# Four attention, time-mixing and MLP layers over a 32×64×256 batch

A Trainium2 kernel in Tile, and a series of changes to it. Each change is traced through the code, then its result is given.

Activations stay feature-major in SBUF as four groups of 512 tokens, `xs[g]`, with the context in `cs[g]`, and each layer updates `xs[g]` in place. The per-group bodies of layers 0, 1, 3 and of layer 2's attention are Python generators; `interleave` traces at most two of them at a time, one segment per turn. TensorE does the projections, transposes and reductions by matrix into PSUM banks of tags `b1` and `b2`, and VectorE, ScalarE and GpSimd do normalisation, softmax, recurrences and activations in SBUF. Each layer opens its own PSUM and SBUF pools with `with` and closes them at its end, while `cp`, `xp`, `wp` and `lp` stay open throughout. The framework derives waits from the tiles that instructions read and write, and a tile waits for a slot of its tag at its first write.

## The kernel

This version passes the check below.

~~~python
import math
from contextlib import ExitStack, contextmanager
import concourse.bass as bass
import concourse.tile as tile
from concourse import mybir
from concourse._compat import with_exitstack
F32 = mybir.dt.float32
U8 = mybir.dt.uint8
AF = mybir.ActivationFunctionType
ALU = mybir.AluOpType
AX = mybir.AxisListType
P = 128
B, S, D = 32, 64, 256
NT = B * S
G = 4
GT = NT // G
GB = B // G
NC = D // P
EPS = 1e-05
FMAX = 3.4028234663852886e38
WSLOT = 2048
C_ID, C_ONES, C_HB, C_HB8, C_SEL, C_GAT, C_M0, C_M1 = 0, 128, 256, 384, 512, 1536, 2560, 2561
C_N = 2562
VECS = [
    ("L0_xattn_ln1_s", 2), ("L0_xattn_ln1_b", 2), ("L0_xattn_b_qkv", 6), ("L0_xattn_b_ao", 2),
    ("L0_xattn_ln2_s", 2), ("L0_xattn_ln2_b", 2), ("L0_xattn_b_q", 2), ("L0_xattn_b_kv", 4),
    ("L0_xattn_b_co", 2), ("L0_xattn_ln3_s", 2), ("L0_xattn_ln3_b", 2), ("L0_xattn_b1", 8),
    ("L0_xattn_b2", 2),
    ("L1_xattn_ln1_w", 2), ("L1_xattn_ln1_b", 2), ("L1_xattn_ln2_w", 2), ("L1_xattn_ln2_b", 2),
    ("L1_xattn_maa_x", 2), ("L1_xattn_maa_stack", 10), ("L1_xattn_time_decay", 2),
    ("L1_xattn_u", 2), ("L1_xattn_gn_w", 2), ("L1_xattn_gn_b", 2), ("L1_xattn_ffn_maa_k", 2),
    ("L1_xattn_ffn_maa_r", 2),
    ("L2_xattn_ln1_scale", 2), ("L2_xattn_ln1_offset", 2), ("L2_xattn_bq1", 16),
    ("L2_xattn_bk1", 16), ("L2_xattn_bo1", 2), ("L2_xattn_bias_k1", 16), ("L2_xattn_bias_v1", 16),
    ("L2_xattn_ln2_scale", 2), ("L2_xattn_ln2_offset", 2), ("L2_xattn_bq2", 16),
    ("L2_xattn_bk2", 16), ("L2_xattn_bo2", 2), ("L2_xattn_bias_k2", 16), ("L2_xattn_bias_v2", 16),
    ("L2_xattn_ln_mlp_scale", 2), ("L2_xattn_ln_mlp_offset", 2), ("L2_xattn_b_fc1", 8),
    ("L2_xattn_b_fc2", 2),
    ("L3_xattn_ln1_w", 2), ("L3_xattn_ln1_b", 2), ("L3_xattn_q_b", 2), ("L3_xattn_k_b", 2),
    ("L3_xattn_v_b", 2), ("L3_xattn_cproj_b", 2), ("L3_xattn_ln2_w", 2), ("L3_xattn_ln2_b", 2),
    ("L3_xattn_fc_b", 8), ("L3_xattn_proj_b", 2),
]
VAT, _n = {}, 0
for _name, _c in VECS:
    VAT[_name] = _n
    _n += _c
NV = _n
L0A, L0B, L0C, L0D, L1A, L1B, L1C, L2A = 0, 1, 2, 3, 4, 5, 6, 7
L2F1, L2F2, L3A, L3B, L3C, NSLOT = 23, 24, 25, 26, 27, 28
@with_exitstack
def kernel_body(
    ctx: ExitStack,
    tc: tile.TileContext,
    xT: bass.AP,
    cT: bass.AP,
    s0: bass.AP,
    m_self: bass.AP,
    m_cross: bass.AP,
    m_key: bass.AP,
    vecs: bass.AP,
    vrow: bass.AP,
    wts: bass.AP,
    cst: bass.AP,
    out: bass.AP,
    upto: int = 4,
):
    nc = tc.nc
    V, A, PL, PE = nc.vector, nc.scalar, nc.gpsimd, nc.tensor
    cp = ctx.enter_context(tc.tile_pool(name="cp", bufs=1))
    xp = ctx.enter_context(tc.tile_pool(name="xp", bufs=1))
    wp = ctx.enter_context(tc.tile_pool(name="wp", bufs=5))
    lp = ctx.enter_context(tc.tile_pool(name="lp", bufs=2))
    psum = {}
    @contextmanager
    def psum_banks(single, double):
        n = f"{single}{len(psum)}"
        with (
            tc.tile_pool(name=f"b1_{n}", bufs=single, space=bass.MemoryType.PSUM) as psum[1],
            tc.tile_pool(name=f"b2_{n}", bufs=double, space=bass.MemoryType.PSUM) as psum[2],
        ):
            yield
    def bank(name):
        return psum[1].tile([P, 512], F32, tag="b1", name=name)
    def banks(name):
        return psum[2].tile([P, 2, 512], F32, tag="b2", name=name)
    ct = cp.tile([P, C_N], F32, name="ct")
    nc.sync.dma_start(ct[:, :C_SEL], cst[:, :C_SEL])
    nc.sync.dma_start(ct[:, C_SEL:], cst[:, C_SEL:])
    vt = cp.tile([P, NV], F32, name="vt")
    nc.sync.dma_start(vt, vecs)
    eps = cp.tile([P, 1], F32, name="eps")
    V.memset(eps, EPS)
    ident = ct[:, C_ID : C_ID + P]
    ones = ct[:, C_ONES : C_ONES + P]
    hb = ct[:, C_HB : C_HB + P]
    hb8 = ct[:, C_HB8 : C_HB8 + P]
    m0 = ct[:, C_M0 : C_M0 + 1]
    m1 = ct[:, C_M1 : C_M1 + 1]
    def vec(name, i=0):
        at = VAT[name] + i
        return vt[:, at : at + 1]
    xs, cs = [], []
    for g in range(G):
        xg = xp.tile([P, NC, GT], F32, name=f"x{g}")
        nc.sync.dma_start(xg, xT[:, g])
        xs.append(xg)
        if g == 0:
            w_first = wp.tile([P, WSLOT], F32, tag="w", name="w_first")
            nc.sync.dma_start(w_first, wts[L0A])
    for g in range(G):
        cg = xp.tile([P, NC, GT], F32, name=f"c{g}")
        nc.gpsimd.dma_start(cg, cT[:, g])
        cs.append(cg)
    def slot(i):
        if i == L0A:
            return w_first
        w = wp.tile([P, WSLOT], F32, tag="w", name=f"w{i}")
        nc.sync.dma_start(w, wts[i])
        return w
    def linear(ps, w, at, n, m, y, k=NC, cols=P):
        for kc in range(k):
            o = at + kc * n + m * P
            PE.matmul(ps, w[:, o : o + cols], y[:, kc, :], start=(kc == 0), stop=(kc == k - 1))
    def norm(xg, mat, wname, bname, pool, nm, shared=True, y=None):
        xc = pool.tile([P, NC, GT], F32, tag="n_xc", name=f"xc_{nm}")
        sq = pool.tile([P, NC, GT], F32, tag="n_sq", name=f"sq_{nm}")
        if y is None:
            y = pool.tile([P, NC, GT], F32, tag="n_y", name=f"y_{nm}")
        if shared:
            mp = bank(f"mp_{nm}")
            for c in range(NC):
                PE.matmul(mp, mat, xg[:, c, :], start=(c == 0), stop=(c == NC - 1))
            V.tensor_tensor(xc, xg, mp.unsqueeze(1).to_broadcast([P, NC, GT]), ALU.subtract)
            A.activation(sq, xc, AF.Square)
            vp = bank(f"vp_{nm}")
            for c in range(NC):
                PE.matmul(vp, mat, sq[:, c, :], start=(c == 0), stop=(c == NC - 1))
            rs = pool.tile([P, GT], F32, tag="n_rs", name=f"rs_{nm}")
            A.activation(rs, vp, AF.Sqrt, bias=eps)
            V.reciprocal(rs, rs)
            PL.tensor_tensor(y, xc, rs.unsqueeze(1).to_broadcast([P, NC, GT]), ALU.mult)
        else:
            mp = banks(f"mp_{nm}")
            for c in range(NC):
                PE.matmul(mp[:, c, :], mat, xg[:, c, :], start=True, stop=True)
            V.tensor_tensor(xc, xg, mp, ALU.subtract)
            A.activation(sq, xc, AF.Square)
            vp = banks(f"vp_{nm}")
            for c in range(NC):
                PE.matmul(vp[:, c, :], mat, sq[:, c, :], start=True, stop=True)
            A.activation(sq, vp, AF.Sqrt, bias=eps)
            V.reciprocal(sq, sq)
            PL.tensor_tensor(y, xc, sq, ALU.mult)
        for c in range(NC):
            V.tensor_scalar(y[:, c, :], y[:, c, :], vec(wname, c), vec(bname, c), ALU.mult, ALU.add)
        return y
    def softmax(s, src, n, keys, pool, nm, scale=1.0):
        mx = pool.tile([P, n], F32, tag="sm_mx", name=f"mx_{nm}")
        V.tensor_reduce(mx, src, AX.X, ALU.max)
        mb = mx
        if len(src.shape) == 4:
            mb = mx.rearrange("p (a b) -> p a b", a=src.shape[1])
        to = s
        if len(src.shape) == 4:
            to = s.rearrange("p (a b) k -> p a b k", a=src.shape[1])
        V.tensor_tensor(to, src, mb.unsqueeze(len(mb.shape)).to_broadcast(list(src.shape)), ALU.subtract)
        A.activation(s, s, AF.Exp, scale=scale)
        sm = pool.tile([P, n], F32, tag="sm_sum", name=f"sm_{nm}")
        V.tensor_reduce(sm, s, AX.X, ALU.add)
        V.reciprocal(sm, sm)
        return sm
    def interleave(parts, lag, most=2):
        parts, going, turn = list(parts), [], lag
        while parts or going:
            if parts and len(going) < most and (turn >= lag or not going):
                going.append(parts.pop(0))
                turn = 0
            turn += 1
            for p in list(going):
                if next(p, True):
                    going.remove(p)
    def transposed(p, pool, nm):
        tp = bank(f"tp_{nm}")
        for bp in range(4):
            PE.transpose(tp[:, bp * P : (bp + 1) * P], p[:, 2 * bp : 2 * bp + 2, :], ident)
        pt = pool.tile([P, 4, P], F32, tag="pt", name=f"pt_{nm}")
        A.copy(pt.rearrange("p a b -> p (a b)"), tp)
        return pt
    def attn16(g, yq, ykv, wq, wk, wv, bq, bk, bv, masked, pool, nm):
        qb = pool.tile([P, NC, GB, 2, S], F32, tag="qb", name=f"qb_{nm}")
        kT = pool.tile([P, NC, GT], F32, tag="kT", name=f"kT_{nm}")
        v = pool.tile([P, 4, D], F32, tag="v", name=f"v_{nm}")
        oT = pool.tile([P, NC, GT], F32, tag="oT", name=f"oT_{nm}")
        for c in range(NC):
            qp = bank(f"qp_{nm}_{c}")
            linear(qp, wq[0], wq[1], wq[2], wq[3] + c, yq)
            qv = qp.rearrange("p (b q) -> p b q", b=GB)
            V.tensor_scalar(qb[:, c, :, 0, :], qv, bq[c], m0, ALU.add, ALU.mult)
            V.tensor_scalar(qb[:, c, :, 1, :], qv, bq[c], m1, ALU.add, ALU.mult)
            kp = bank(f"kp_{nm}_{c}")
            linear(kp, wk[0], wk[1], wk[2], wk[3] + c, ykv)
            A.activation(kT[:, c, :], kp, AF.Identity, bias=bk[c])
            yield
        for h in range(2):
            vp = bank(f"vp_{nm}_{h}")
            for i in range(2):
                bp = 2 * h + i
                for kc in range(NC):
                    o = wv[1] + kc * wv[2] + wv[3] * P
                    PE.matmul(
                        vp[:, i * D : (i + 1) * D], ykv[:, kc, bp * P : (bp + 1) * P],
                        wv[0][:, o : o + D], start=(kc == 0), stop=(kc == NC - 1),
                    )
            A.copy(v[:, 2 * h : 2 * h + 2, :].rearrange("p a d -> p (a d)"), vp)
        yield
        def weights(pr):
            c, rows = pr // 4, slice(32 * (pr % 4), 32 * (pr % 4) + 32)
            sp = bank(f"sp_{nm}_{pr}")
            for b in range(GB):
                PE.matmul(
                    sp[:, b * S : (b + 1) * S], qb[rows, c, b, :, :],
                    kT[rows, c, b * S : (b + 1) * S], start=True, stop=True,
                )
            s = pool.tile([P, GB, S], F32, tag="s", name=f"s_{nm}_{pr}", bufs=6)
            masked(s, sp.rearrange("p (b k) -> p b k", b=GB))
            rc = softmax(s, s, GB, S, pool, f"{nm}_{pr}")
            PL.tensor_tensor(s, s, rc.unsqueeze(2).to_broadcast([P, GB, S]), ALU.mult)
            return s
        def gathered(pr, s, pv):
            rows = slice(32 * (pr % 4), 32 * (pr % 4) + 32)
            pt = transposed(s, pool, f"{nm}_{pr}")
            for b2 in range(2):
                half = slice(64 * b2, 64 * b2 + 64)
                for bp in range(4):
                    PE.matmul(
                        pv[rows, b2, bp * P : (bp + 1) * P], v[half, bp, 32 * pr : 32 * pr + 32],
                        pt[half, bp, :], start=True, stop=True,
                    )
        def own(c, pv):
            pvv = pv.rearrange("p a (b h q) -> p (a b) h q", h=2, q=S)
            t = pool.tile([P, GB, S], F32, tag="ot", name=f"ot_{nm}_{c}")
            V.tensor_scalar(t, pvv[:, :, 0, :], m0, bv[c], ALU.mult, ALU.add)
            ov = oT[:, c, :].rearrange("p (b a q) -> p b a q", a=2, q=S)
            for b2 in range(2):
                V.scalar_tensor_tensor(
                    ov[:, :, b2, :], pvv[:, 4 * b2 : 4 * b2 + 4, 1, :], m1,
                    t[:, 4 * b2 : 4 * b2 + 4, :], ALU.mult, ALU.add,
                )
        ahead = [weights(0), weights(1)]
        yield
        for pr in range(8):
            if pr + 2 < 8:
                ahead.append(weights(pr + 2))
            if pr % 4 == 0:
                pv = banks(f"pv_{nm}_{pr}")
            gathered(pr, ahead.pop(0), pv)
            if pr % 4 == 3:
                own(pr // 4, pv)
            yield
        return oT
    def add_linear(xg, w, at, n, y, k, bias, nm):
        for m in range(NC):
            ps = bank(f"al_{nm}_{m}")
            linear(ps, w, at, n, m, y, k)
            if bias is None:
                V.tensor_tensor(xg[:, m, :], ps, xg[:, m, :], ALU.add)
            else:
                V.scalar_tensor_tensor(xg[:, m, :], ps, bias[m], xg[:, m, :], ALU.add, ALU.add)
    def mlp(xg, y, w1, w2, b1, b2, func, pool, nm):
        h = pool.tile([P, 8, GT], F32, tag="hm", name=f"hm_{nm}", bufs=1)
        for m in range(8):
            ps = bank(f"h_{nm}_{m}")
            linear(ps, w1, 0, 1024, m, y)
            A.activation(h[:, m, :], ps, func, bias=vec(b1, m))
            if m % 2:
                yield
        add_linear(xg, w2, 0, D, h, 8, [vec(b2, 0), vec(b2, 1)], nm)
    def cols(name, at=0):
        return [vec(name, at), vec(name, at + 1)]
    with ExitStack() as st:
        st.enter_context(psum_banks(4, 2))
        kp0 = st.enter_context(tc.tile_pool(name="kp0", bufs=1))
        p0 = st.enter_context(tc.tile_pool(name="p0", bufs=2))
        ms = kp0.tile([P, S], F32, name="ms")
        mc = kp0.tile([P, B, S], F32, name="mc")
        for h in range(2):
            nc.scalar.dma_start(ms[64 * h : 64 * h + 64, :], m_self)
            nc.gpsimd.dma_start(mc[64 * h : 64 * h + 64, :, :], m_cross)
        ns = kp0.tile([P, S], F32, name="ns")
        V.tensor_scalar(ns, ms, 10000.0, -10000.0, ALU.mult, ALU.add)
        V.tensor_scalar_mul(ms, ms, 0.25)
        ncr = kp0.tile([P, B, S], F32, name="ncr")
        V.tensor_scalar(ncr, mc, 10000.0, -10000.0, ALU.mult, ALU.add)
        V.tensor_scalar_mul(mc, mc, 0.25)
        wa, wb, wc, wd = slot(L0A), slot(L0B), slot(L0C), slot(L0D)
        def layer0(g):
            xg = xs[g]
            def mask_self(s, sp):
                V.tensor_tensor(s, sp, ms.unsqueeze(1).to_broadcast([P, GB, S]), ALU.mult)
                PL.tensor_tensor(s, s, ns.unsqueeze(1).to_broadcast([P, GB, S]), ALU.add)
            def mask_cross(s, sp):
                V.tensor_tensor(s, sp, mc[:, g * GB : (g + 1) * GB, :], ALU.mult)
                PL.tensor_tensor(s, s, ncr[:, g * GB : (g + 1) * GB, :], ALU.add)
            y = norm(xg, ones, "L0_xattn_ln1_s", "L0_xattn_ln1_b", lp, f"a{g}")
            bn = "L0_xattn_b_qkv"
            o = yield from attn16(
                g, y, y, (wa, 0, 768, 0), (wa, 0, 768, 2), (wa, 0, 768, 4),
                cols(bn, 0), cols(bn, 2), cols(bn, 4), mask_self, p0, f"a{g}",
            )
            add_linear(xg, wa, 1536, D, o, NC, cols("L0_xattn_b_ao"), f"a{g}")
            yield
            y = norm(xg, ones, "L0_xattn_ln2_s", "L0_xattn_ln2_b", lp, f"b{g}")
            bn = "L0_xattn_b_kv"
            o = yield from attn16(
                g, y, cs[g], (wb, 0, D, 0), (wb, 512, 512, 0), (wb, 512, 512, 2),
                cols("L0_xattn_b_q"), cols(bn, 0), cols(bn, 2), mask_cross, p0, f"b{g}",
            )
            add_linear(xg, wb, 1536, D, o, NC, cols("L0_xattn_b_co"), f"b{g}")
            yield
            y = norm(xg, ones, "L0_xattn_ln3_s", "L0_xattn_ln3_b", lp, f"c{g}")
            yield from mlp(xg, y, wc, wd, "L0_xattn_b1", "L0_xattn_b2", AF.Gelu_apprx_tanh, p0, f"c{g}")
        interleave([layer0(g) for g in range(G)], 9)
    if upto < 2:
        for g in range(G):
            nc.sync.dma_start(out[:, g], xs[g])
        return
    def bt(ap):
        return ap.rearrange("p (b t) -> p b t", b=GB)
    def cbt(ap):
        return ap.rearrange("p c (b t) -> p (c b) t", b=GB)
    def shift(sx, xa, cg, t):
        sv, xv = cbt(sx), cbt(xa)
        PL.tensor_tensor(sv[:, :, 1:], xv[:, :, :-1], xv[:, :, 1:], ALU.subtract)
        PL.tensor_tensor(sv[:, :, 0:1], cbt(cg)[:, :, t : t + 1], xv[:, :, 0:1], ALU.subtract)
    with psum_banks(6, 1), tc.tile_pool(name="k1", bufs=1) as k1, tc.tile_pool(name="p1", bufs=2) as p1:
        s0t = k1.tile([P, NC, 8, B], F32, name="s0t")
        nc.scalar.dma_start(s0t, s0)
        wa, wb, wc = slot(L1A), slot(L1B), slot(L1C)
        def layer1(g):
            xg, cg = xs[g], cs[g]
            def big(tag, bufs=2):
                return p1.tile([P, NC, GT], F32, tag=tag, name=f"{tag}_{g}", bufs=bufs)
            xa = norm(xg, ones, "L1_xattn_ln1_w", "L1_xattn_ln1_b", lp, f"d{g}")
            sx = big("sx")
            shift(sx, xa, cg, 1)
            xx = big("xm", 4)
            for c in range(NC):
                V.scalar_tensor_tensor(
                    xx[:, c, :], sx[:, c, :], vec("L1_xattn_maa_x", c), xa[:, c, :], ALU.mult, ALU.add
                )
            t5 = p1.tile([P, GT], F32, tag="t5", name=f"t5_{g}")
            t5b = p1.tile([32, GT], F32, tag="t5b", name=f"t5b_{g}")
            ps = bank(f"t5p_{g}")
            linear(ps, wa, 0, 160, 0, xx)
            A.activation(t5, ps, AF.Tanh)
            ps = bank(f"t5bp_{g}")
            linear(ps[:32, :], wa, 0, 160, 1, xx, cols=32)
            A.activation(t5b, ps[:32, :], AF.Tanh)
            def mixed(f):
                xm = p1.tile([P, NC, GT], F32, tag="xm", name=f"xm_{g}_{f}", bufs=4)
                for c in range(NC):
                    mp = bank(f"mp_{g}_{f}_{c}")
                    if f < 4:
                        rows = slice(32 * f, 32 * f + 32)
                        PE.matmul(mp, wa[rows, 448 + c * P : 448 + (c + 1) * P], t5[rows, :], start=True, stop=True)
                    else:
                        PE.matmul(mp, wa[:32, 704 + c * P : 704 + (c + 1) * P], t5b, start=True, stop=True)
                    V.scalar_tensor_tensor(
                        xm[:, c, :], mp, vec("L1_xattn_maa_stack", 2 * f + c), sx[:, c, :], ALU.add, ALU.mult
                    )
                PL.tensor_tensor(xm, xm, xa, ALU.add)
                return xm
            yield
            xw = mixed(1)
            dw = p1.tile([64, GT], F32, tag="dw", name=f"dw_{g}")
            ps = bank(f"dwp_{g}")
            linear(ps[:64, :], wa, 320, 64, 0, xw, cols=64)
            A.activation(dw, ps[:64, :], AF.Tanh)
            ws = big("ws")
            PL.memset(cbt(ws)[:, :, 0:1], 0.0)
            for c in range(NC):
                ps = bank(f"wp_{g}_{c}")
                PE.matmul(ps, wa[:64, 960 + c * P : 960 + (c + 1) * P], dw, start=True, stop=True)
                e = p1.tile([P, GT], F32, tag="e", name=f"e_{g}_{c}", bufs=1)
                A.activation(e, ps, AF.Exp, bias=vec("L1_xattn_time_decay", c))
                A.activation(bt(ws[:, c, :])[:, :, 1:], bt(e)[:, :, :-1], AF.Exp, scale=-1.0)
            k, v, r, gt = big("k"), big("v"), big("r"), big("gt")
            yield
            xk = mixed(0)
            for c in range(NC):
                ps = bank(f"kp1_{g}_{c}")
                linear(ps, wb, 0, D, c, xk)
                A.copy(k[:, c, :], ps)
            yield
            xv = mixed(2)
            for c in range(NC):
                ps = bank(f"vp1_{g}_{c}")
                linear(ps, wb, 512, D, c, xv)
                A.copy(v[:, c, :], ps)
            yield
            xr = mixed(3)
            for c in range(NC):
                ps = bank(f"rp1_{g}_{c}")
                linear(ps, wb, 1024, D, c, xr)
                A.copy(r[:, c, :], ps)
            yield
            xgt = mixed(4)
            for c in range(NC):
                ps = bank(f"gp1_{g}_{c}")
                linear(ps, wb, 1536, D, c, xgt)
                A.activation(gt[:, c, :], ps, AF.Silu)
            yield
            def states(c, j):
                vj = bank(f"vj_{g}_{c}_{j}")
                PE.matmul(vj, ct[:, C_SEL + j * P : C_SEL + (j + 1) * P], v[:, c, :], start=True, stop=True)
                a = p1.tile([P, GT], F32, tag="a", name=f"a_{g}_{c}_{j}", bufs=6)
                PL.tensor_copy(bt(a)[:, :, 0:1], s0t[:, c, j, g * GB : (g + 1) * GB].unsqueeze(2))
                V.tensor_tensor(bt(a)[:, :, 1:], bt(vj)[:, :, :-1], bt(k[:, c, :])[:, :, :-1], ALU.mult)
                V.tensor_tensor_scan(a, ws[:, c, :], a, 0.0, ALU.mult, ALU.add)
                PL.tensor_tensor(a, a, r[:, c, :], ALU.mult)
                return a
            for c in range(NC):
                ahead = [states(c, 0), states(c, 1)]
                ruk = p1.tile([P, GT], F32, tag="ruk", name=f"ruk_{g}_{c}")
                V.scalar_tensor_tensor(ruk, r[:, c, :], vec("L1_xattn_u", c), k[:, c, :], ALU.mult, ALU.mult)
                yield
                op = bank(f"op_{g}_{c}")
                for j in range(8):
                    if j + 2 < 8:
                        ahead.append(states(c, j + 2))
                    PE.matmul(
                        op, ct[:, C_GAT + j * P : C_GAT + (j + 1) * P], ahead.pop(0),
                        start=(j == 0), stop=(j == 7),
                    )
                    yield
                bp = bank(f"bp_{g}_{c}")
                PE.matmul(bp, hb, ruk, start=True, stop=True)
                V.tensor_tensor(v[:, c, :], bp, v[:, c, :], ALU.mult)
                V.tensor_tensor(v[:, c, :], op, v[:, c, :], ALU.add)
            og = norm(v, hb8, "L1_xattn_gn_w", "L1_xattn_gn_b", lp, f"gn{g}", shared=False)
            PL.tensor_tensor(og, og, gt, ALU.mult)
            add_linear(xg, wc, 0, D, og, NC, None, f"d{g}")
            yield
            xa = norm(xg, ones, "L1_xattn_ln2_w", "L1_xattn_ln2_b", lp, f"e{g}")
            sx = big("sx")
            shift(sx, xa, cg, 0)
            xk, xr = big("xm", 4), big("xm", 4)
            for c in range(NC):
                V.scalar_tensor_tensor(
                    xk[:, c, :], sx[:, c, :], vec("L1_xattn_ffn_maa_k", c), xa[:, c, :], ALU.mult, ALU.add
                )
                V.scalar_tensor_tensor(
                    xr[:, c, :], sx[:, c, :], vec("L1_xattn_ffn_maa_r", c), xa[:, c, :], ALU.mult, ALU.add
                )
            yield
            kk, rr = big("k"), big("r")
            for c in range(NC):
                ps = bank(f"kk_{g}_{c}")
                linear(ps, wc, 512, D, c, xk)
                A.activation(kk[:, c, :], ps, AF.Relu)
                ps = bank(f"rr_{g}_{c}")
                linear(ps, wc, 1024, D, c, xr)
                A.activation(rr[:, c, :], ps, AF.Sigmoid)
            PL.tensor_tensor(kk, kk, kk, ALU.mult)
            for c in range(NC):
                ps = bank(f"kv_{g}_{c}")
                linear(ps, wc, 1536, D, c, kk)
                V.tensor_tensor(rr[:, c, :], ps, rr[:, c, :], ALU.mult)
            PL.tensor_tensor(xg, xg, rr, ALU.add)
        interleave([layer1(g) for g in range(G)], 16)
    if upto < 3:
        for g in range(G):
            nc.sync.dma_start(out[:, g], xs[g])
        return
    def bias_attn(a, qd, g, h, w, pool):
        nm = f"{a}{qd}{g}"
        wqk, wvo, vb = w(qd)
        v = pool.tile([P, 4, 512], F32, tag="v2", name=f"v2_{nm}")
        o = pool.tile([P, 4, GT], F32, tag="o2", name=f"o2_{nm}")
        def values(bp):
            ps = bank(f"v2p_{nm}_{bp}")
            for kc in range(NC):
                PE.matmul(
                    ps, cs[g][:, kc, bp * P : (bp + 1) * P], wvo[:, 512 * kc : 512 * kc + 512],
                    start=(kc == 0), stop=(kc == NC - 1),
                )
            V.tensor_tensor(v[:, bp, :], ps, vb, ALU.add)
        def weights(pp):
            q = pool.tile([P, 2, GT], F32, tag="q2", name=f"q2_{nm}_{pp}")
            k = pool.tile([P, 2, GB, S + 1], F32, tag="k2", name=f"k2_{nm}_{pp}")
            for h2 in range(2):
                hd = 4 * qd + 2 * pp + h2
                ps = bank(f"q2p_{nm}_{pp}_{h2}")
                linear(ps, wqk, 0, 512, 2 * pp + h2, h)
                A.activation(q[:, h2, :], ps, AF.Identity, bias=vec(f"L2_xattn_bq{a}", hd))
                ps = bank(f"k2p_{nm}_{pp}_{h2}")
                linear(ps, wqk, 1024, 512, 2 * pp + h2, cs[g])
                V.tensor_scalar_add(k[:, h2, :, :S], bt(ps), vec(f"L2_xattn_bk{a}", hd))
                PL.tensor_copy(
                    k[:, h2, :, S : S + 1],
                    vec(f"L2_xattn_bias_k{a}", hd).unsqueeze(1).to_broadcast([P, GB, 1]),
                )
            sp = banks(f"s2p_{nm}_{pp}")
            for b in range(GB):
                for h2 in range(2):
                    PE.matmul(
                        sp[64 * h2 : 64 * h2 + 64, b // 4, (b % 4) * (S + 1) : (b % 4 + 1) * (S + 1)],
                        q[:, h2, b * S : (b + 1) * S], k[:, h2, b, :], start=True, stop=True,
                    )
            s = pool.tile([P, GB, S + 1], F32, tag="s2", name=f"s2_{nm}_{pp}")
            src = sp[:, :, : 4 * (S + 1)].rearrange("p a (b k) -> p a b k", k=S + 1)
            rc = softmax(s, src, GB, S + 1, pool, f"{nm}_{pp}", scale=1.0 / math.sqrt(128.0))
            pn = pool.tile([P, GB, S], F32, tag="pn", name=f"pn_{nm}_{pp}", bufs=3)
            PL.tensor_tensor(pn, s[:, :, :S], rc.unsqueeze(2).to_broadcast([P, GB, S]), ALU.mult)
            return pn
        def gathered(pp, pn):
            pt = transposed(pn, pool, f"{nm}_{pp}")
            pv = [bank(f"pv2_{nm}_{pp}_{b2}") for b2 in range(2)]
            for h2 in range(2):
                hc = slice((2 * pp + h2) * P, (2 * pp + h2 + 1) * P)
                for bp in range(4):
                    for b2 in range(2):
                        half = slice(64 * b2, 64 * b2 + 64)
                        at = h2 * 256 + bp * S
                        PE.matmul(
                            pv[b2][:, at : at + S], v[half, bp, hc], pt[half, bp, h2 * S : (h2 + 1) * S],
                            start=True, stop=True,
                        )
            for h2 in range(2):
                hd = 4 * qd + 2 * pp + h2
                ov = o[:, 2 * pp + h2, :].rearrange("p (b a q) -> p b a q", a=2, q=S)
                bv = vec(f"L2_xattn_bias_v{a}", hd)
                src = [t[:, h2 * 256 : h2 * 256 + 256].rearrange("p (b q) -> p b q", q=S) for t in pv]
                A.activation(ov[:, :, 0, :], src[0], AF.Identity, bias=bv)
                V.tensor_scalar_add(ov[:, :, 1, :], src[1], bv)
        w0 = weights(0)
        yield
        values(0)
        values(1)
        yield
        w1 = weights(1)
        yield
        values(2)
        values(3)
        gathered(0, w0)
        yield
        gathered(1, w1)
        yield
        bo = cols(f"L2_xattn_bo{a}") if qd == 0 else None
        add_linear(xs[g], wvo, 1024, D, o, 4, bo, f"o2{nm}")
    for a in (1, 2):
        with psum_banks(4, 2), tc.tile_pool(name=f"k2{a}", bufs=1) as k2, tc.tile_pool(name=f"p2{a}", bufs=2) as p2:
            hs = []
            for g in range(G):
                h = k2.tile([P, NC, GT], F32, name=f"h{a}{g}")
                norm(xs[g], ones, f"L2_xattn_ln{a}_scale", f"L2_xattn_ln{a}_offset", lp, f"f{a}{g}", y=h)
                hs.append(h)
            loaded = {}
            def w(qd):
                if qd not in loaded:
                    wqk = slot(L2A + 8 * (a - 1) + 2 * qd)
                    wvo = slot(L2A + 8 * (a - 1) + 2 * qd + 1)
                    at = slice(512 * qd, 512 * qd + 512)
                    vb = p2.tile([P, 512], F32, tag="vb", name=f"vb_{a}_{qd}")
                    vs = p2.tile([P, 512], F32, tag="vs", name=f"vs_{a}_{qd}")
                    nc.sync.dma_start(vb, vrow[a - 1, 0:1, at].to_broadcast([P, 512]))
                    nc.sync.dma_start(vs, vrow[a - 1, 1:2, at].to_broadcast([P, 512]))
                    PL.tensor_tensor(vb, vb, vs, ALU.subtract)
                    loaded[qd] = wqk, wvo, vb
                return loaded[qd]
            interleave([bias_attn(a, qd, g, hs[g], w, p2) for qd in range(4) for g in range(G)], 3)
    with psum_banks(4, 2), tc.tile_pool(name="p2m", bufs=2) as p2:
        wa, wb = slot(L2F1), slot(L2F2)
        for g in range(G):
            y = norm(xs[g], ones, "L2_xattn_ln_mlp_scale", "L2_xattn_ln_mlp_offset", lp, f"h{g}")
            for _ in mlp(xs[g], y, wa, wb, "L2_xattn_b_fc1", "L2_xattn_b_fc2", AF.Gelu, p2, f"h{g}"):
                pass
    if upto < 4:
        for g in range(G):
            nc.sync.dma_start(out[:, g], xs[g])
        return
    with psum_banks(4, 2), tc.tile_pool(name="k3", bufs=1) as k3, tc.tile_pool(name="p3", bufs=2) as p3:
        mu = k3.tile([P, NT], U8, name="mu")
        nc.scalar.dma_start(mu, m_key.to_broadcast([P, NT]))
        mk = k3.tile([P, B, S], F32, name="mk")
        V.tensor_scalar(mk.rearrange("p b k -> p (b k)"), mu, 1.0, FMAX, ALU.subtract, ALU.mult)
        wa, wb, wc = slot(L3A), slot(L3B), slot(L3C)
        def layer3(g):
            xg = xs[g]
            def mask_keys(s, sp):
                V.scalar_tensor_tensor(s, sp, 0.25, mk[:, g * GB : (g + 1) * GB, :], ALU.mult, ALU.add)
            y = norm(xg, ones, "L3_xattn_ln1_w", "L3_xattn_ln1_b", lp, f"i{g}")
            o = yield from attn16(
                g, y, cs[g], (wa, 0, D, 0), (wa, 512, D, 0), (wa, 1024, D, 0),
                cols("L3_xattn_q_b"), cols("L3_xattn_k_b"), cols("L3_xattn_v_b"), mask_keys, p3, f"i{g}",
            )
            add_linear(xg, wa, 1536, D, o, NC, cols("L3_xattn_cproj_b"), f"i{g}")
            yield
            y = norm(xg, ones, "L3_xattn_ln2_w", "L3_xattn_ln2_b", lp, f"j{g}")
            yield from mlp(xg, y, wb, wc, "L3_xattn_fc_b", "L3_xattn_proj_b", AF.Gelu_apprx_tanh, p3, f"j{g}")
            nc.sync.dma_start(out[:, g], xg)
        interleave([layer3(g) for g in range(G)], 8)
def _constants():
    import numpy as np
    c = np.zeros((P, C_N), np.float32)
    i = np.arange(P)
    head = i // 8
    same = head[:, None] == head[None, :]
    c[:, C_ID : C_ID + P] = np.eye(P)
    c[:, C_ONES : C_ONES + P] = 1.0 / D
    c[:, C_HB : C_HB + P] = same
    c[:, C_HB8 : C_HB8 + P] = same / 8.0
    for j in range(8):
        sel = same & ((i % 8) == j)[:, None]
        c[:, C_SEL + j * P : C_SEL + (j + 1) * P] = sel
        c[:, C_GAT + j * P : C_GAT + (j + 1) * P] = sel.T
    c[:, C_M0] = (i // 16) % 2 == 0
    c[:, C_M1] = (i // 16) % 2 == 1
    return c
def _layout(inputs):
    import numpy as np
    f = {k: np.asarray(v) for k, v in inputs.items()}
    def rows(w):
        return w.reshape(-1, P, w.shape[1]).transpose(1, 0, 2).reshape(P, -1)
    def tall(w):
        return np.concatenate([w, np.zeros((P - w.shape[0], w.shape[1]), w.dtype)], 0)
    def slot(*parts):
        w = np.concatenate(parts, 1)
        return np.concatenate([w, np.zeros((P, WSLOT - w.shape[1]), w.dtype)], 1)
    l0 = {k[9:]: v for k, v in f.items() if k.startswith("L0_xattn_")}
    l1 = {k[9:]: v for k, v in f.items() if k.startswith("L1_xattn_")}
    l2 = {k[9:]: v for k, v in f.items() if k.startswith("L2_xattn_")}
    l3 = {k[9:]: v for k, v in f.items() if k.startswith("L3_xattn_")}
    w2 = l1["maa_w2"]
    slots = [
        slot(rows(l0["w_qkv"]), rows(l0["w_ao"])),
        slot(rows(l0["w_q"]), rows(l0["w_kv"]), rows(l0["w_co"])),
        slot(rows(l0["w1"])),
        slot(rows(l0["w2"])),
        slot(rows(l1["maa_w1"]), rows(l1["td_w1"]), w2[:4].reshape(P, D), tall(w2[4]), tall(l1["td_w2"])),
        slot(*(rows(l1[n].T) for n in ("Wk", "Wv", "Wr", "Wg"))),
        slot(*(rows(l1[n].T) for n in ("Wo", "Wfk", "Wfr", "Wfv"))),
    ]
    for a in "12":
        for q in range(4):
            at = slice(512 * q, 512 * q + 512)
            slots.append(slot(rows(l2["wq" + a][:, at]), rows(l2["wk" + a][:, at])))
            slots.append(slot(rows(l2["wv" + a][:, at]), rows(l2["wo" + a][at])))
    slots += [
        slot(rows(l2["w_fc1"])),
        slot(rows(l2["w_fc2"])),
        slot(*(rows(l3[n]) for n in ("q_w", "k_w", "v_w", "cproj_w"))),
        slot(rows(l3["fc_w"])),
        slot(rows(l3["proj_w"])),
    ]
    def feature_major(x):
        return x.reshape(G, GT, NC, P).transpose(3, 0, 2, 1)
    ctx = f["ctx_2048"]
    arrays = {
        "xT": feature_major(f["x"]),
        "cT": feature_major(ctx),
        "s0": ctx[:, 2:10].reshape(B, NC, P, 8).transpose(2, 1, 3, 0),
        "m_self": f["mask_1x1xSxS2_fc1"].reshape(S, S),
        "m_cross": f["mask_Bx1xSxS2_ff1"].reshape(B, S, S).transpose(1, 0, 2),
        "m_key": np.ascontiguousarray(f["mask_BxS2_bf1"]).view(np.uint8).reshape(1, NT),
        "vecs": np.concatenate([f[n].reshape(-1, P).T for n, _ in VECS], 1),
        "vrow": np.stack([np.stack([l2[f"b{v}"].reshape(-1), l2[f"bias_v{a}"].reshape(-1)]) for a, v in (("1", "v1"), ("2", "v2"))]),
        "wts": np.stack(slots),
        "cst": _constants(),
    }
    return {k: np.ascontiguousarray(v) for k, v in arrays.items()}
def build(arrays, upto=4):
    import concourse.bacc as bacc
    nc = bacc.Bacc("TRN2", target_bir_lowering=False, num_devices=1)
    args = [
        nc.dram_tensor(f"in_{n}", a.shape, mybir.dt.from_np(a.dtype), kind="ExternalInput").ap()
        for n, a in arrays.items()
    ]
    args.append(nc.dram_tensor("out_0", (P, G, NC, GT), F32, kind="ExternalOutput").ap())
    with tile.TileContext(nc) as tc:
        kernel_body(tc, *args, upto=upto)
    return nc
def kernel(**inputs):
    from concourse.bass_utils import run_bass_kernel_spmd
    arrays = _layout(inputs)
    nc = build(arrays)
    r = run_bass_kernel_spmd(nc, [{f"in_{n}": a for n, a in arrays.items()}], core_ids=[0])
    got = r.results[0]["out_0"]
    return got.transpose(1, 3, 2, 0).reshape(B, S, D)
~~~

## The check

Each version is built for the chip and then run in the instruction-level simulator with its race detector on. The run must end, and the outputs must be finite and agree with the reference within bounds. A version can fail by a data race (a PSUM bank conflict among them), a semaphore race, a deadlock, NaN or inf, wrong values, a read of memory that it has not written, or a refusal by the build. The simulator fills memory that was never written with NaN and refuses most reads of bytes that still belong to an earlier tile. Tile gives a tile its slot at its first write; tiles of one tag take their slots in the order in which the code first writes them, while other ready work may be reordered; a deadlock over slots is found when the kernel is built.

## Change 1, to the kernel above

~~~diff
--- before.py
+++ after.py
@@ -62,7 +62,6 @@
     wts: bass.AP,
     cst: bass.AP,
     out: bass.AP,
-    upto: int = 4,
 ):
     nc = tc.nc
     V, A, PL, PE = nc.vector, nc.scalar, nc.gpsimd, nc.tensor
@@ -186,7 +185,7 @@
         pt = pool.tile([P, 4, P], F32, tag="pt", name=f"pt_{nm}")
         A.copy(pt.rearrange("p a b -> p (a b)"), tp)
         return pt
-    def attn16(g, yq, ykv, wq, wk, wv, bq, bk, bv, masked, pool, nm):
+    def attn16(yq, ykv, wq, wk, wv, bq, bk, bv, masked, pool, nm):
         qb = pool.tile([P, NC, GB, 2, S], F32, tag="qb", name=f"qb_{nm}")
         kT = pool.tile([P, NC, GT], F32, tag="kT", name=f"kT_{nm}")
         v = pool.tile([P, 4, D], F32, tag="v", name=f"v_{nm}")
@@ -304,7 +303,7 @@
             y = norm(xg, ones, "L0_xattn_ln1_s", "L0_xattn_ln1_b", lp, f"a{g}")
             bn = "L0_xattn_b_qkv"
             o = yield from attn16(
-                g, y, y, (wa, 0, 768, 0), (wa, 0, 768, 2), (wa, 0, 768, 4),
+                y, y, (wa, 0, 768, 0), (wa, 0, 768, 2), (wa, 0, 768, 4),
                 cols(bn, 0), cols(bn, 2), cols(bn, 4), mask_self, p0, f"a{g}",
             )
             add_linear(xg, wa, 1536, D, o, NC, cols("L0_xattn_b_ao"), f"a{g}")
@@ -312,7 +311,7 @@
             y = norm(xg, ones, "L0_xattn_ln2_s", "L0_xattn_ln2_b", lp, f"b{g}")
             bn = "L0_xattn_b_kv"
             o = yield from attn16(
-                g, y, cs[g], (wb, 0, D, 0), (wb, 512, 512, 0), (wb, 512, 512, 2),
+                y, cs[g], (wb, 0, D, 0), (wb, 512, 512, 0), (wb, 512, 512, 2),
                 cols("L0_xattn_b_q"), cols(bn, 0), cols(bn, 2), mask_cross, p0, f"b{g}",
             )
             add_linear(xg, wb, 1536, D, o, NC, cols("L0_xattn_b_co"), f"b{g}")
@@ -320,10 +319,6 @@
             y = norm(xg, ones, "L0_xattn_ln3_s", "L0_xattn_ln3_b", lp, f"c{g}")
             yield from mlp(xg, y, wc, wd, "L0_xattn_b1", "L0_xattn_b2", AF.Gelu_apprx_tanh, p0, f"c{g}")
         interleave([layer0(g) for g in range(G)], 9)
-    if upto < 2:
-        for g in range(G):
-            nc.sync.dma_start(out[:, g], xs[g])
-        return
     def bt(ap):
         return ap.rearrange("p (b t) -> p b t", b=GB)
     def cbt(ap):
@@ -468,10 +463,6 @@
                 V.tensor_tensor(rr[:, c, :], ps, rr[:, c, :], ALU.mult)
             PL.tensor_tensor(xg, xg, rr, ALU.add)
         interleave([layer1(g) for g in range(G)], 16)
-    if upto < 3:
-        for g in range(G):
-            nc.sync.dma_start(out[:, g], xs[g])
-        return
     def bias_attn(a, qd, g, h, w, pool):
         nm = f"{a}{qd}{g}"
         wqk, wvo, vb = w(qd)
@@ -571,14 +562,11 @@
             interleave([bias_attn(a, qd, g, hs[g], w, p2) for qd in range(4) for g in range(G)], 3)
     with psum_banks(4, 2), tc.tile_pool(name="p2m", bufs=2) as p2:
         wa, wb = slot(L2F1), slot(L2F2)
-        for g in range(G):
+        def mixing(g):
             y = norm(xs[g], ones, "L2_xattn_ln_mlp_scale", "L2_xattn_ln_mlp_offset", lp, f"h{g}")
-            for _ in mlp(xs[g], y, wa, wb, "L2_xattn_b_fc1", "L2_xattn_b_fc2", AF.Gelu, p2, f"h{g}"):
-                pass
-    if upto < 4:
-        for g in range(G):
-            nc.sync.dma_start(out[:, g], xs[g])
-        return
+            yield
+            yield from mlp(xs[g], y, wa, wb, "L2_xattn_b_fc1", "L2_xattn_b_fc2", AF.Gelu, p2, f"h{g}")
+        interleave([mixing(g) for g in range(G)], 2)
     with psum_banks(4, 2), tc.tile_pool(name="k3", bufs=1) as k3, tc.tile_pool(name="p3", bufs=2) as p3:
         mu = k3.tile([P, NT], U8, name="mu")
         nc.scalar.dma_start(mu, m_key.to_broadcast([P, NT]))
@@ -591,7 +579,7 @@
                 V.scalar_tensor_tensor(s, sp, 0.25, mk[:, g * GB : (g + 1) * GB, :], ALU.mult, ALU.add)
             y = norm(xg, ones, "L3_xattn_ln1_w", "L3_xattn_ln1_b", lp, f"i{g}")
             o = yield from attn16(
-                g, y, cs[g], (wa, 0, D, 0), (wa, 512, D, 0), (wa, 1024, D, 0),
+                y, cs[g], (wa, 0, D, 0), (wa, 512, D, 0), (wa, 1024, D, 0),
                 cols("L3_xattn_q_b"), cols("L3_xattn_k_b"), cols("L3_xattn_v_b"), mask_keys, p3, f"i{g}",
             )
             add_linear(xg, wa, 1536, D, o, NC, cols("L3_xattn_cproj_b"), f"i{g}")
@@ -669,7 +657,7 @@
         "cst": _constants(),
     }
     return {k: np.ascontiguousarray(v) for k, v in arrays.items()}
-def build(arrays, upto=4):
+def build(arrays):
     import concourse.bacc as bacc
     nc = bacc.Bacc("TRN2", target_bir_lowering=False, num_devices=1)
     args = [
@@ -678,7 +666,7 @@
     ]
     args.append(nc.dram_tensor("out_0", (P, G, NC, GT), F32, kind="ExternalOutput").ap())
     with tile.TileContext(nc) as tc:
-        kernel_body(tc, *args, upto=upto)
+        kernel_body(tc, *args)
     return nc
 def kernel(**inputs):
     from concourse.bass_utils import run_bass_kernel_spmd
~~~

The change removes `upto` and its early exits, drops the unused `g` argument of `attn16`, and turns layer 2's MLP loop into `mixing` generators run by `interleave` with a lag of 2. Two things are to be checked: whether every first write of an `hm` tile and of a `b1` bank can get its slot when two groups overlap, and whether `attn16` still receives matching arguments at all three call sites.

`interleave` starts group 1 in round 3, since the lag is 2. Group 0 runs `norm` in round 1, then `m` = 0, 1 in round 2 and so on to 6, 7 in round 5, and `add_linear` in round 6. Group 1 runs `norm` in round 3, `m` = 0, 1 in round 4 and 2, 3 in round 5. The code therefore writes the four banks `h_h1_0` to `h_h1_3` before `al_h0_0`.

Tag `hm` has `bufs=1`. `hm_h0` holds that slot until group 0's `add_linear` has read it, so no activation can write `hm_h1`. Without those activations `h_h1_0` to `h_h1_3` are never read, and they keep all four `b1` slots. `h_h0_6` and `h_h0_7` do come free, because `hm_h0` already has its slot. `al_h0_0` then waits for a bank, the banks wait for `hm_h1`, `hm_h1` waits for `hm_h0`, and `hm_h0` waits for `al_h0_0`.

`attn16` now has eleven parameters, all three calls pass eleven, and its body names no `g`. The circle of slots alone stops the build.

Verdict: it deadlocks.

Result: the version deadlocked.

~~~text
DeadlockException: Deadlock detected!
Tile hm_h1_10746 (needed by I-10750, InstActivation from kernel.py::273) is waiting for a slot of tag 'hm' of pool 'p2m' (bufs=1); all of that tag's slots are held by hm_h0_10704.
Tile al_h0_0_10771 (needed by I-10772, InstMatmult from kernel.py::122) is waiting for a slot of tag 'b1' of pool 'b1_42' (bufs=4); all of that tag's slots are held by h_h1_0_10747, h_h1_1_10751, h_h1_2_10763, h_h1_3_10767.
If the tiles on a line above must be live at the same time, raise bufs= for their tag or give some of them another tag.
  line 674, in kernel: nc = build(arrays)
  line 668, in build: with tile.TileContext(nc) as tc:
~~~

## Change 2, to the kernel above

~~~diff
--- before.py
+++ after.py
@@ -410,29 +410,22 @@
                 linear(ps, wb, 1536, D, c, xgt)
                 A.activation(gt[:, c, :], ps, AF.Silu)
             yield
-            def states(c, j):
-                vj = bank(f"vj_{g}_{c}_{j}")
-                PE.matmul(vj, ct[:, C_SEL + j * P : C_SEL + (j + 1) * P], v[:, c, :], start=True, stop=True)
-                a = p1.tile([P, GT], F32, tag="a", name=f"a_{g}_{c}_{j}", bufs=6)
-                PL.tensor_copy(bt(a)[:, :, 0:1], s0t[:, c, j, g * GB : (g + 1) * GB].unsqueeze(2))
-                V.tensor_tensor(bt(a)[:, :, 1:], bt(vj)[:, :, :-1], bt(k[:, c, :])[:, :, :-1], ALU.mult)
-                V.tensor_tensor_scan(a, ws[:, c, :], a, 0.0, ALU.mult, ALU.add)
-                PL.tensor_tensor(a, a, r[:, c, :], ALU.mult)
-                return a
-            for c in range(NC):
-                ahead = [states(c, 0), states(c, 1)]
+            for c in range(NC):
+                op = bank(f"op_{g}_{c}")
+                for j in range(8):
+                    vj = bank(f"vj_{g}_{c}_{j}")
+                    PE.matmul(vj, ct[:, C_SEL + j * P : C_SEL + (j + 1) * P], v[:, c, :], start=True, stop=True)
+                    a = p1.tile([P, GT], F32, tag="a", name=f"a_{g}_{c}_{j}", bufs=3)
+                    PL.tensor_copy(bt(a)[:, :, 0:1], s0t[:, c, j, g * GB : (g + 1) * GB].unsqueeze(2))
+                    V.tensor_tensor(
+                        bt(a)[:, :, 1:], bt(vj)[:, :, :-1], bt(k[:, c, :])[:, :, :-1], ALU.mult
+                    )
+                    V.tensor_tensor_scan(a, ws[:, c, :], a, 0.0, ALU.mult, ALU.add)
+                    PL.tensor_tensor(a, a, r[:, c, :], ALU.mult)
+                    PE.matmul(op, ct[:, C_GAT + j * P : C_GAT + (j + 1) * P], a, start=(j == 0), stop=(j == 7))
+                    yield
                 ruk = p1.tile([P, GT], F32, tag="ruk", name=f"ruk_{g}_{c}")
                 V.scalar_tensor_tensor(ruk, r[:, c, :], vec("L1_xattn_u", c), k[:, c, :], ALU.mult, ALU.mult)
-                yield
-                op = bank(f"op_{g}_{c}")
-                for j in range(8):
-                    if j + 2 < 8:
-                        ahead.append(states(c, j + 2))
-                    PE.matmul(
-                        op, ct[:, C_GAT + j * P : C_GAT + (j + 1) * P], ahead.pop(0),
-                        start=(j == 0), stop=(j == 7),
-                    )
-                    yield
                 bp = bank(f"bp_{g}_{c}")
                 PE.matmul(bp, hb, ruk, start=True, stop=True)
                 V.tensor_tensor(v[:, c, :], bp, v[:, c, :], ALU.mult)
@@ -467,7 +460,7 @@
                 linear(ps, wc, 1536, D, c, kk)
                 V.tensor_tensor(rr[:, c, :], ps, rr[:, c, :], ALU.mult)
             PL.tensor_tensor(xg, xg, rr, ALU.add)
-        interleave([layer1(g) for g in range(G)], 16)
+        interleave([layer1(g) for g in range(G)], 12)
     if upto < 3:
         for g in range(G):
             nc.sync.dma_start(out[:, g], xs[g])
~~~

The change inlines `states` into the loop over `j`, dropping the two-step lookahead, cuts tag `a` from six buffers to three, moves `ruk` after the loop, and lowers `layer1`'s lag from 16 to 12. Two things are to be checked: whether tiles of tags `a` and `b1` always get slots while two groups hold `op`, and whether `v`, `k` and `r` keep their values until their last reads.

A tile of tag `a` is first written by `PL.tensor_copy` and last read by the `op` matmul of the same `j`, before the `yield`. None lives across a turn, so three slots cover it. Lag 12 starts group 1 in round 13, and `op_0_1` and `op_1_0` overlap in rounds 19 to 23. Only `op` stays in `b1` across a yield, so a first write finds two `op` banks live at most, and its own `vj` or `bp` makes three of six. The earliest unissued instruction always finds a slot, because every other earlier bank has had its last read. Each `op` is a whole 2 KiB bank, so the other group's `start=True` clears bits elsewhere.

`ruk` for `c` = 1 is the last read of `k` and `r`, in round 23 for group 0. `kk` and `rr` follow in round 25, when only group 1 holds one of the two slots of each tag. The `bp` line overwrites `v[:, c, :]` after all eight `vj` matmuls of that `c`, and the tracked write-after-read keeps that order.

Verdict: it passes the check.

Result: the version passed the check.

## Change 3, to the kernel above

~~~diff
--- before.py
+++ after.py
@@ -62,7 +62,6 @@
     wts: bass.AP,
     cst: bass.AP,
     out: bass.AP,
-    upto: int = 4,
 ):
     nc = tc.nc
     V, A, PL, PE = nc.vector, nc.scalar, nc.gpsimd, nc.tensor
@@ -186,7 +185,7 @@
         pt = pool.tile([P, 4, P], F32, tag="pt", name=f"pt_{nm}")
         A.copy(pt.rearrange("p a b -> p (a b)"), tp)
         return pt
-    def attn16(g, yq, ykv, wq, wk, wv, bq, bk, bv, masked, pool, nm):
+    def attn16(yq, ykv, wq, wk, wv, bq, bk, bv, masked, pool, nm):
         qb = pool.tile([P, NC, GB, 2, S], F32, tag="qb", name=f"qb_{nm}")
         kT = pool.tile([P, NC, GT], F32, tag="kT", name=f"kT_{nm}")
         v = pool.tile([P, 4, D], F32, tag="v", name=f"v_{nm}")
@@ -266,8 +265,8 @@
                 V.tensor_tensor(xg[:, m, :], ps, xg[:, m, :], ALU.add)
             else:
                 V.scalar_tensor_tensor(xg[:, m, :], ps, bias[m], xg[:, m, :], ALU.add, ALU.add)
-    def mlp(xg, y, w1, w2, b1, b2, func, pool, nm):
-        h = pool.tile([P, 8, GT], F32, tag="hm", name=f"hm_{nm}", bufs=1)
+    def mlp(xg, y, w1, w2, b1, b2, func, pool, nm, bufs=1):
+        h = pool.tile([P, 8, GT], F32, tag="hm", name=f"hm_{nm}", bufs=bufs)
         for m in range(8):
             ps = bank(f"h_{nm}_{m}")
             linear(ps, w1, 0, 1024, m, y)
@@ -304,7 +303,7 @@
             y = norm(xg, ones, "L0_xattn_ln1_s", "L0_xattn_ln1_b", lp, f"a{g}")
             bn = "L0_xattn_b_qkv"
             o = yield from attn16(
-                g, y, y, (wa, 0, 768, 0), (wa, 0, 768, 2), (wa, 0, 768, 4),
+                y, y, (wa, 0, 768, 0), (wa, 0, 768, 2), (wa, 0, 768, 4),
                 cols(bn, 0), cols(bn, 2), cols(bn, 4), mask_self, p0, f"a{g}",
             )
             add_linear(xg, wa, 1536, D, o, NC, cols("L0_xattn_b_ao"), f"a{g}")
@@ -312,7 +311,7 @@
             y = norm(xg, ones, "L0_xattn_ln2_s", "L0_xattn_ln2_b", lp, f"b{g}")
             bn = "L0_xattn_b_kv"
             o = yield from attn16(
-                g, y, cs[g], (wb, 0, D, 0), (wb, 512, 512, 0), (wb, 512, 512, 2),
+                y, cs[g], (wb, 0, D, 0), (wb, 512, 512, 0), (wb, 512, 512, 2),
                 cols("L0_xattn_b_q"), cols(bn, 0), cols(bn, 2), mask_cross, p0, f"b{g}",
             )
             add_linear(xg, wb, 1536, D, o, NC, cols("L0_xattn_b_co"), f"b{g}")
@@ -320,10 +319,6 @@
             y = norm(xg, ones, "L0_xattn_ln3_s", "L0_xattn_ln3_b", lp, f"c{g}")
             yield from mlp(xg, y, wc, wd, "L0_xattn_b1", "L0_xattn_b2", AF.Gelu_apprx_tanh, p0, f"c{g}")
         interleave([layer0(g) for g in range(G)], 9)
-    if upto < 2:
-        for g in range(G):
-            nc.sync.dma_start(out[:, g], xs[g])
-        return
     def bt(ap):
         return ap.rearrange("p (b t) -> p b t", b=GB)
     def cbt(ap):
@@ -332,7 +327,7 @@
         sv, xv = cbt(sx), cbt(xa)
         PL.tensor_tensor(sv[:, :, 1:], xv[:, :, :-1], xv[:, :, 1:], ALU.subtract)
         PL.tensor_tensor(sv[:, :, 0:1], cbt(cg)[:, :, t : t + 1], xv[:, :, 0:1], ALU.subtract)
-    with psum_banks(6, 1), tc.tile_pool(name="k1", bufs=1) as k1, tc.tile_pool(name="p1", bufs=2) as p1:
+    with tc.tile_pool(name="k1", bufs=1) as k1, tc.tile_pool(name="p1", bufs=2) as p1:
         s0t = k1.tile([P, NC, 8, B], F32, name="s0t")
         nc.scalar.dma_start(s0t, s0)
         wa, wb, wc = slot(L1A), slot(L1B), slot(L1C)
@@ -381,7 +376,7 @@
             for c in range(NC):
                 ps = bank(f"wp_{g}_{c}")
                 PE.matmul(ps, wa[:64, 960 + c * P : 960 + (c + 1) * P], dw, start=True, stop=True)
-                e = p1.tile([P, GT], F32, tag="e", name=f"e_{g}_{c}", bufs=1)
+                e = p1.tile([P, GT], F32, tag="e", name=f"e_{g}_{c}")
                 A.activation(e, ps, AF.Exp, bias=vec("L1_xattn_time_decay", c))
                 A.activation(bt(ws[:, c, :])[:, :, 1:], bt(e)[:, :, :-1], AF.Exp, scale=-1.0)
             k, v, r, gt = big("k"), big("v"), big("r"), big("gt")
@@ -468,10 +463,6 @@
                 V.tensor_tensor(rr[:, c, :], ps, rr[:, c, :], ALU.mult)
             PL.tensor_tensor(xg, xg, rr, ALU.add)
         interleave([layer1(g) for g in range(G)], 16)
-    if upto < 3:
-        for g in range(G):
-            nc.sync.dma_start(out[:, g], xs[g])
-        return
     def bias_attn(a, qd, g, h, w, pool):
         nm = f"{a}{qd}{g}"
         wqk, wvo, vb = w(qd)
@@ -571,14 +562,11 @@
             interleave([bias_attn(a, qd, g, hs[g], w, p2) for qd in range(4) for g in range(G)], 3)
     with psum_banks(4, 2), tc.tile_pool(name="p2m", bufs=2) as p2:
         wa, wb = slot(L2F1), slot(L2F2)
-        for g in range(G):
+        def mixing(g):
             y = norm(xs[g], ones, "L2_xattn_ln_mlp_scale", "L2_xattn_ln_mlp_offset", lp, f"h{g}")
-            for _ in mlp(xs[g], y, wa, wb, "L2_xattn_b_fc1", "L2_xattn_b_fc2", AF.Gelu, p2, f"h{g}"):
-                pass
-    if upto < 4:
-        for g in range(G):
-            nc.sync.dma_start(out[:, g], xs[g])
-        return
+            yield
+            yield from mlp(xs[g], y, wa, wb, "L2_xattn_b_fc1", "L2_xattn_b_fc2", AF.Gelu, p2, f"h{g}", 2)
+        interleave([mixing(g) for g in range(G)], 2)
     with psum_banks(4, 2), tc.tile_pool(name="k3", bufs=1) as k3, tc.tile_pool(name="p3", bufs=2) as p3:
         mu = k3.tile([P, NT], U8, name="mu")
         nc.scalar.dma_start(mu, m_key.to_broadcast([P, NT]))
@@ -591,7 +579,7 @@
                 V.scalar_tensor_tensor(s, sp, 0.25, mk[:, g * GB : (g + 1) * GB, :], ALU.mult, ALU.add)
             y = norm(xg, ones, "L3_xattn_ln1_w", "L3_xattn_ln1_b", lp, f"i{g}")
             o = yield from attn16(
-                g, y, cs[g], (wa, 0, D, 0), (wa, 512, D, 0), (wa, 1024, D, 0),
+                y, cs[g], (wa, 0, D, 0), (wa, 512, D, 0), (wa, 1024, D, 0),
                 cols("L3_xattn_q_b"), cols("L3_xattn_k_b"), cols("L3_xattn_v_b"), mask_keys, p3, f"i{g}",
             )
             add_linear(xg, wa, 1536, D, o, NC, cols("L3_xattn_cproj_b"), f"i{g}")
@@ -669,7 +657,7 @@
         "cst": _constants(),
     }
     return {k: np.ascontiguousarray(v) for k, v in arrays.items()}
-def build(arrays, upto=4):
+def build(arrays):
     import concourse.bacc as bacc
     nc = bacc.Bacc("TRN2", target_bir_lowering=False, num_devices=1)
     args = [
@@ -678,7 +666,7 @@
     ]
     args.append(nc.dram_tensor("out_0", (P, G, NC, GT), F32, kind="ExternalOutput").ap())
     with tile.TileContext(nc) as tc:
-        kernel_body(tc, *args, upto=upto)
+        kernel_body(tc, *args)
     return nc
 def kernel(**inputs):
     from concourse.bass_utils import run_bass_kernel_spmd
~~~

The change removes `upto` and `attn16`'s unused `g`, interleaves layer 2's MLP as `mixing` with two `hm` buffers, gives `e` the pool's default of two, and drops `psum_banks(6, 1)` from layer 1. Two things are to be checked: whether the tiles of `p1` fit in SBUF beside the other open pools, and whether `bank` and `banks` draw from open PSUM pools throughout `layer1`.

Per partition, `p1` asks for 8 KiB each for `sx`, `ws`, `k`, `v`, `r` and `gt`, 16 for `xm`, 12 for `a`, and 4 each for `t5`, `t5b`, `dw`, `ruk` and, with two buffers, `e`: 96 KiB. `cp`, `xp`, `wp`, `lp` and `k1` hold about 11, 32, 40, 28 and 2 KiB, together 113. The Trainium skill's page "SBUF — State Buffer" gives about 208 KiB usable, which leaves 95. So `p1` is too large, yet its `with` line states no tile sizes; they come from the tile calls in `layer1`.

The first segment of `layer1(0)` calls `norm` with pool `lp` before `big("sx")` asks `p1` for anything. `norm` reaches `mp = bank(f"mp_{nm}")`, which draws from `psum[1]`. Layer 1 no longer enters `psum_banks`, so the entry still names the pool from layer 0's `psum_banks(4, 2)`, which closed with the `ExitStack` `st`. The build refuses a tile from a closed pool there, before `e` is ever requested.

Verdict: the build refuses it.

Result: the version was refused by the build.

~~~text
AssertionError: assertion failed: !self.released
  line 179, in interleave: if next(p, True):
  line 338, in layer1: xa = norm(xg, ones, "L1_xattn_ln1_w", "L1_xattn_ln1_b", lp, f"d{g}")
  line 129, in norm: mp = bank(f"mp_{nm}")
  line 82, in bank: return psum[1].tile([P, 512], F32, tag="b1", name=name)
~~~

## Change 4, to the kernel above

~~~diff
--- before.py
+++ after.py
@@ -381,7 +381,7 @@
             for c in range(NC):
                 ps = bank(f"wp_{g}_{c}")
                 PE.matmul(ps, wa[:64, 960 + c * P : 960 + (c + 1) * P], dw, start=True, stop=True)
-                e = p1.tile([P, GT], F32, tag="e", name=f"e_{g}_{c}", bufs=1)
+                e = p1.tile([P, GT], F32, tag="e", name=f"e_{g}_{c}")
                 A.activation(e, ps, AF.Exp, bias=vec("L1_xattn_time_decay", c))
                 A.activation(bt(ws[:, c, :])[:, :, 1:], bt(e)[:, :, :-1], AF.Exp, scale=-1.0)
             k, v, r, gt = big("k"), big("v"), big("r"), big("gt")
~~~

The change drops `bufs=1` from the `e` tile in `layer1`, so that tag takes the default of two buffers from pool `p1`. Two things are to be checked: whether `p1`, with its second `e` buffer, fits in each SBUF partition beside `cp`, `xp`, `wp`, `lp` and `k1`, and whether each `e` tile is read into `ws` before its slot is reused.

A [P, 512] F32 tile takes 2 KiB of a partition, and a [P, 2, 512] tile takes 4 KiB. In `p1`, `sx`, `ws`, `k`, `v`, `r` and `gt` have two buffers of 4 KiB each, 48 KiB in all; `xm` has four, 16 KiB; `a` has six of 2 KiB, 12 KiB. `t5`, `t5b`, `dw` and `ruk` take 4 KiB each, 16 KiB. Fewer partitions in `t5b` and `dw` save nothing. `e` now takes 4 KiB, so `p1` needs 96.

Beside it stand `cp` with 2562 + 250 + 1 floats, about 11 KiB, `xp` with eight 4 KiB tiles, 32, `wp` with five 8 KiB slots, 40, `lp` with 28, and `k1` with 2. They total 113 KiB. The Trainium skill's page "SBUF — State Buffer" gives about 208 KiB usable per partition on trn2, so about 95 are left for 96.

Each `e` is read by the activation into `ws` directly after its write, so its reuse is ordered. The pool nevertheless has no place in SBUF, and the build refuses it.

Verdict: the build refuses it.

Result: the version was refused by the build.

~~~text
ValueError: Not enough space for pool "p1" with 96 kb per partition, max_allocated=0 in MemoryType.SB. There was 94.78125 kb per partition left
  Pool allocated at kernel.py:335
  line 686, in kernel: nc = build(arrays)
  line 681, in build: kernel_body(tc, *args, upto=upto)
~~~

## Change 5, to the kernel above

~~~diff
--- before.py
+++ after.py
@@ -62,7 +62,6 @@
     wts: bass.AP,
     cst: bass.AP,
     out: bass.AP,
-    upto: int = 4,
 ):
     nc = tc.nc
     V, A, PL, PE = nc.vector, nc.scalar, nc.gpsimd, nc.tensor
@@ -186,7 +185,7 @@
         pt = pool.tile([P, 4, P], F32, tag="pt", name=f"pt_{nm}")
         A.copy(pt.rearrange("p a b -> p (a b)"), tp)
         return pt
-    def attn16(g, yq, ykv, wq, wk, wv, bq, bk, bv, masked, pool, nm):
+    def attn16(yq, ykv, wq, wk, wv, bq, bk, bv, masked, pool, nm):
         qb = pool.tile([P, NC, GB, 2, S], F32, tag="qb", name=f"qb_{nm}")
         kT = pool.tile([P, NC, GT], F32, tag="kT", name=f"kT_{nm}")
         v = pool.tile([P, 4, D], F32, tag="v", name=f"v_{nm}")
@@ -266,8 +265,8 @@
                 V.tensor_tensor(xg[:, m, :], ps, xg[:, m, :], ALU.add)
             else:
                 V.scalar_tensor_tensor(xg[:, m, :], ps, bias[m], xg[:, m, :], ALU.add, ALU.add)
-    def mlp(xg, y, w1, w2, b1, b2, func, pool, nm):
-        h = pool.tile([P, 8, GT], F32, tag="hm", name=f"hm_{nm}", bufs=1)
+    def mlp(xg, y, w1, w2, b1, b2, func, pool, nm, bufs=1):
+        h = pool.tile([P, 8, GT], F32, tag="hm", name=f"hm_{nm}", bufs=bufs)
         for m in range(8):
             ps = bank(f"h_{nm}_{m}")
             linear(ps, w1, 0, 1024, m, y)
@@ -304,7 +303,7 @@
             y = norm(xg, ones, "L0_xattn_ln1_s", "L0_xattn_ln1_b", lp, f"a{g}")
             bn = "L0_xattn_b_qkv"
             o = yield from attn16(
-                g, y, y, (wa, 0, 768, 0), (wa, 0, 768, 2), (wa, 0, 768, 4),
+                y, y, (wa, 0, 768, 0), (wa, 0, 768, 2), (wa, 0, 768, 4),
                 cols(bn, 0), cols(bn, 2), cols(bn, 4), mask_self, p0, f"a{g}",
             )
             add_linear(xg, wa, 1536, D, o, NC, cols("L0_xattn_b_ao"), f"a{g}")
@@ -312,7 +311,7 @@
             y = norm(xg, ones, "L0_xattn_ln2_s", "L0_xattn_ln2_b", lp, f"b{g}")
             bn = "L0_xattn_b_kv"
             o = yield from attn16(
-                g, y, cs[g], (wb, 0, D, 0), (wb, 512, 512, 0), (wb, 512, 512, 2),
+                y, cs[g], (wb, 0, D, 0), (wb, 512, 512, 0), (wb, 512, 512, 2),
                 cols("L0_xattn_b_q"), cols(bn, 0), cols(bn, 2), mask_cross, p0, f"b{g}",
             )
             add_linear(xg, wb, 1536, D, o, NC, cols("L0_xattn_b_co"), f"b{g}")
@@ -320,10 +319,6 @@
             y = norm(xg, ones, "L0_xattn_ln3_s", "L0_xattn_ln3_b", lp, f"c{g}")
             yield from mlp(xg, y, wc, wd, "L0_xattn_b1", "L0_xattn_b2", AF.Gelu_apprx_tanh, p0, f"c{g}")
         interleave([layer0(g) for g in range(G)], 9)
-    if upto < 2:
-        for g in range(G):
-            nc.sync.dma_start(out[:, g], xs[g])
-        return
     def bt(ap):
         return ap.rearrange("p (b t) -> p b t", b=GB)
     def cbt(ap):
@@ -468,10 +463,6 @@
                 V.tensor_tensor(rr[:, c, :], ps, rr[:, c, :], ALU.mult)
             PL.tensor_tensor(xg, xg, rr, ALU.add)
         interleave([layer1(g) for g in range(G)], 16)
-    if upto < 3:
-        for g in range(G):
-            nc.sync.dma_start(out[:, g], xs[g])
-        return
     def bias_attn(a, qd, g, h, w, pool):
         nm = f"{a}{qd}{g}"
         wqk, wvo, vb = w(qd)
@@ -571,14 +562,11 @@
             interleave([bias_attn(a, qd, g, hs[g], w, p2) for qd in range(4) for g in range(G)], 3)
     with psum_banks(4, 2), tc.tile_pool(name="p2m", bufs=2) as p2:
         wa, wb = slot(L2F1), slot(L2F2)
-        for g in range(G):
+        def mixing(g):
             y = norm(xs[g], ones, "L2_xattn_ln_mlp_scale", "L2_xattn_ln_mlp_offset", lp, f"h{g}")
-            for _ in mlp(xs[g], y, wa, wb, "L2_xattn_b_fc1", "L2_xattn_b_fc2", AF.Gelu, p2, f"h{g}"):
-                pass
-    if upto < 4:
-        for g in range(G):
-            nc.sync.dma_start(out[:, g], xs[g])
-        return
+            yield
+            yield from mlp(xs[g], y, wa, wb, "L2_xattn_b_fc1", "L2_xattn_b_fc2", AF.Gelu, p2, f"h{g}", 2)
+        interleave([mixing(g) for g in range(G)], 2)
     with psum_banks(4, 2), tc.tile_pool(name="k3", bufs=1) as k3, tc.tile_pool(name="p3", bufs=2) as p3:
         mu = k3.tile([P, NT], U8, name="mu")
         nc.scalar.dma_start(mu, m_key.to_broadcast([P, NT]))
@@ -591,7 +579,7 @@
                 V.scalar_tensor_tensor(s, sp, 0.25, mk[:, g * GB : (g + 1) * GB, :], ALU.mult, ALU.add)
             y = norm(xg, ones, "L3_xattn_ln1_w", "L3_xattn_ln1_b", lp, f"i{g}")
             o = yield from attn16(
-                g, y, cs[g], (wa, 0, D, 0), (wa, 512, D, 0), (wa, 1024, D, 0),
+                y, cs[g], (wa, 0, D, 0), (wa, 512, D, 0), (wa, 1024, D, 0),
                 cols("L3_xattn_q_b"), cols("L3_xattn_k_b"), cols("L3_xattn_v_b"), mask_keys, p3, f"i{g}",
             )
             add_linear(xg, wa, 1536, D, o, NC, cols("L3_xattn_cproj_b"), f"i{g}")
@@ -669,7 +657,7 @@
         "cst": _constants(),
     }
     return {k: np.ascontiguousarray(v) for k, v in arrays.items()}
-def build(arrays, upto=4):
+def build(arrays):
     import concourse.bacc as bacc
     nc = bacc.Bacc("TRN2", target_bir_lowering=False, num_devices=1)
     args = [
@@ -678,7 +666,7 @@
     ]
     args.append(nc.dram_tensor("out_0", (P, G, NC, GT), F32, kind="ExternalOutput").ap())
     with tile.TileContext(nc) as tc:
-        kernel_body(tc, *args, upto=upto)
+        kernel_body(tc, *args)
     return nc
 def kernel(**inputs):
     from concourse.bass_utils import run_bass_kernel_spmd
~~~

The change removes `upto` and its early exits, drops `attn16`'s unused `g`, adds a `bufs` argument to `mlp`, and interleaves layer 2's MLP as `mixing` generators with a lag of 2 and two `hm` buffers. Two things are to be checked: whether every `hm` tile and `b1` bank gets its slot when two groups overlap, and whether `p2m` with two `hm` buffers fits in SBUF.

Lag 2 starts group 1 in round 3, and `interleave` keeps at most two groups going. Group 0 first writes `hm_h0` in round 2 and reads it last in `add_linear` in round 6; group 1 first writes `hm_h1` in round 4. Group 2 starts in round 7, after group 0 has ended, so two `hm` slots cover every overlap. `y`, which now also lives across yields, is last read with `m` = 7 in its group's fifth turn, so the two `n_y` slots of `lp` cover it too. Each `h_` bank is read by its activation before the next `yield`, and `mp`, `vp` and the `al_` banks are likewise read within their turn. No `b1` bank is live across a yield, so every first write in code order finds one of four. `hm_h1` never waits for `add_linear` of group 0, and its activations free their banks.

`mlp` takes only `hm` from `p2m`: 8 × 512 × 4 bytes is 16 KiB, twice 32 KiB. `cp`, `xp`, `wp` and `lp` add about 11, 32, 40 and 28, together 143 of about 208 usable KiB.

The `mlp` calls of layers 0 and 3 omit `bufs` and keep one buffer. `attn16` has eleven parameters and receives eleven at each call.

Verdict: it passes the check.

Result: the version passed the check.
